# A change to a kernel

A Trainium2 kernel in raw Bass. Each change is traced through the code before it is run; then its result is given, and at the end why.

## The inputs

From the reference program:

~~~python
kernel_name = 'mk_gnn_resnorm_d1_gnn_r8_8547be'
_drawn_inputs = setup_inputs
def setup_inputs(seed: int=0):
    np.random.seed(seed)
    _w = jnp.asarray
    def _rec_inputs():
        import jax
        import jax.numpy as jnp
        _gk = jax.random.key(seed)
        x = -0.0001006 + 1 * jax.random.normal(jax.random.fold_in(_gk, 1), (12500, 96), jnp.float32)
        _s = jax.random.randint(jax.random.fold_in(_gk, 2), (200000,), 0, 12500, jnp.int32)
        _d = jax.random.randint(jax.random.fold_in(_gk, 3), (200000,), 0, 12500, jnp.int32)
        _loop = jnp.arange(12500, dtype=jnp.int32)
        src = jnp.concatenate([_s, _d, _loop])
        dst = jnp.concatenate([_d, _s, _loop])
        _o = jnp.argsort(dst, stable=True)
        src = src[_o]
        dst = dst[_o]
        edge_attr_96 = 5.93493e-05 + 1.00006 * jax.random.normal(jax.random.fold_in(_gk, 11), (412500, 96), jnp.float32)
        return (x, src, dst, edge_attr_96)
    x, src, dst, edge_attr_96 = _rec_inputs()
    def _L0_gnn_setup():
        import jax, jax.numpy as jnp
        import numpy as np
        N_NODES = 6250
        N_EDGES = 100000
        IN_DIM = 96
        NUM_HEADS = 8
        HEAD_DIM = IN_DIM // NUM_HEADS
        key = jax.random.key(seed)
        ks = jax.random.split(key, 11)
        s = 1.0 / np.sqrt(IN_DIM)
        return {'x': jax.random.normal(ks[0], (N_NODES, IN_DIM), dtype=jnp.float32), 'edge_index': jax.random.randint(ks[1], (2, N_EDGES), 0, N_NODES, dtype=jnp.int64), 'edge_attr': jax.random.normal(ks[2], (N_EDGES, IN_DIM), dtype=jnp.float32), 'Wq': jax.random.normal(ks[3], (IN_DIM, IN_DIM), dtype=jnp.float32) * s, 'bq': jax.random.normal(ks[4], (IN_DIM,), dtype=jnp.float32) * s, 'Wk': jax.random.normal(ks[5], (IN_DIM, IN_DIM), dtype=jnp.float32) * s, 'bk': jax.random.normal(ks[6], (IN_DIM,), dtype=jnp.float32) * s, 'We': jax.random.normal(ks[7], (IN_DIM, IN_DIM), dtype=jnp.float32) * s, 'be': jax.random.normal(ks[8], (IN_DIM,), dtype=jnp.float32) * s, 'Wv': jax.random.normal(ks[9], (IN_DIM, IN_DIM), dtype=jnp.float32) * s, 'bv': jax.random.normal(ks[10], (IN_DIM,), dtype=jnp.float32) * s}
    _L0_gnn_all = _L0_gnn_setup()
    _L0_gnn_in = {k: v for k, v in _L0_gnn_all.items() if k in ('Wq', 'bq', 'Wk', 'bk', 'We', 'be', 'Wv', 'bv')}
    del _L0_gnn_all
    return {'x': x, 'src': src, 'dst': dst, 'edge_attr_96': edge_attr_96, 'L0_gnn_Wq': _L0_gnn_in['Wq'], 'L0_gnn_bq': _L0_gnn_in['bq'], 'L0_gnn_Wk': _L0_gnn_in['Wk'], 'L0_gnn_bk': _L0_gnn_in['bk'], 'L0_gnn_We': _L0_gnn_in['We'], 'L0_gnn_be': _L0_gnn_in['be'], 'L0_gnn_Wv': _L0_gnn_in['Wv'], 'L0_gnn_bv': _L0_gnn_in['bv']}
def setup_inputs(seed=0):
    import zlib
    import numpy as np
    out = dict(_drawn_inputs(seed))
    spreads = {}
    factors = {}
    for name, (base, spread) in spreads.items():
        noise = np.random.default_rng([zlib.crc32(name.encode()), seed]).standard_normal(out[name].shape)
        drawn = base * np.exp(spread * noise) if base else spread * noise
        out[name] = jnp.asarray(drawn.astype(out[name].dtype))
    for name, factor in factors.items():
        out[name] = (out[name] * factor).astype(out[name].dtype)
    return out
~~~

## The kernel

This version passes the check below. Parts that the changes do not touch are left out, as marked.

~~~python
from contextlib import ExitStack
import concourse.bass as bass
from concourse import mybir
ALU = mybir.AluOpType
ACT = mybir.ActivationFunctionType
AX_X = mybir.AxisListType.X
F32 = mybir.dt.float32
BF16 = mybir.dt.bfloat16
I32 = mybir.dt.int32
I16 = mybir.dt.int16
P = 128
HEADS = 8
G = 4
CHUNK = P * G
WIN = 32
WIN_SHIFT = 5
PARTS = 3
SUM_LAG = 5
DEPTH = 4
OUT_RING = 8
TURN_DST = 9
SQ = 32
SEL = WIN * PARTS
SEL_READ = 106
RING = 8
HALF = RING // 2
EA_RING = 16
EA_GROUP = 4
EA_AHEAD = EA_RING - 1
IDX_RING = 16
IDX_GROUP = 4
IDX_AHEAD = 8
NP = 125
NP16 = 112
BATCH = 4
NOWHERE = -1.0e6
def at_least(engine, sem, value):
    if not (isinstance(value, int) and value <= 0):
        engine.wait_ge(sem, value)
def run_steps(engine, step, chunks, lag, round_values=None, lead=0, unroll=RING, ahead=0):
    rounds = (chunks - 1 - ahead) // unroll
    for s in range(-lead, unroll):
        step(s, s % unroll, None)
    with engine.Fori(1, rounds) as i:
        values = [None] * unroll if round_values is None else round_values(i)
        for u in range(unroll):
            step(i * unroll + u, u, values[u])
    for s in range(rounds * unroll, chunks + lag):
        step(s, s % unroll, None)
# ... lines 50 to 58 left out
def gnn_kernel(nc, x, src, dst, edge_attr, Wq, bq, Wk, bk, We, be, Wv, bv, out):
    N, D = x.shape
    E = src.shape[0]
    HD = D // HEADS
    DA = D + 1
    DZ = D + HEADS
    C = (E + CHUNK - 1) // CHUNK
    FULL = E // CHUNK
    DUP = C * CHUNK - E
    NQ = 115
    NJ = FULL // NQ
    TILES = N // NP
    N_PAD = (N + WIN + P - 1) // P * P
    QSCALE = float(HD) ** -0.5
    EPS_LN = 1e-5
    assert NQ * NJ == FULL and FULL == C - 1 and NP * TILES == N
    BATCHES = TILES // BATCH
# ... lines 76 to 78 left out
    kv_dram = nc.dram_tensor("kv_table", (N, 2 * D), F32)
    q_dram = nc.dram_tensor("q_table", (N_PAD * PARTS, D), BF16)
    dst16_dram = nc.dram_tensor("dst_by_chunk", (C * CHUNK,), I16)
    base_dram = nc.dram_tensor("chunk_base", (C,), I32)
    extra_dram = nc.dram_tensor("chunk_extra_windows", (C,), I32)
    with ExitStack() as ctx:
        def sb(name, shape, dt=F32):
            return ctx.enter_context(nc.sbuf_tensor(name, shape, dt))
        def sem(name):
            return ctx.enter_context(nc.semaphore(name))
        iota_i = sb("iota_i", [P, P], I32)
        part_i = sb("part_i", [P, 1], I32)
        iota = sb("iota", [P, P])
# ... lines 92 to 97 left out
        kv_mem = sb("kv_mem", [P, RING * G * 2 * D])
        kv = kv_mem[:, :].rearrange("p (c g d) -> p c g d", g=G, d=2 * D)
# ... lines 100 to 104 left out
        dst16 = ea_mem[0:NQ, NJ * CHUNK:NJ * CHUNK * 3 // 2].bitcast(I16)
        q_out = ea_mem[:, NJ * CHUNK * 3 // 2:NJ * CHUNK * 3 // 2 + 2 * BATCH * PARTS * D].bitcast(BF16).rearrange(
            "p (u j k d) -> p u j k d", j=BATCH, k=PARTS, d=D)
        q_rest = sb("q_rest", [P, 2, BATCH, D])
        zero = sb("zero", [P, 1])
        pad_rows = sb("pad_rows", [N_PAD - N, PARTS * D], BF16)
        accT = sb("accT", [P, N_PAD])
        xT = accT[0:DA, 0:N]
        spare = sb("spare", [P, NJ * CHUNK])
        dst_nat = spare[0:NQ, 0:NJ * CHUNK]
        dst16_end = sb("dst16_end", [1, CHUNK], I16)
        dst_end_row = sb("dst_end_row", [1, CHUNK], I32)
        dst_end = sb("dst_end", [P, G], I32)
        src_end = sb("src_end", [P, G], I32)
        lohi = sb("lohi", [P, 4, NJ])
        lohi_i = sb("lohi_i", [P, 4, NJ], I32)
        lohi_end = sb("lohi_end", [1, 4])
        lohi_end_i = sb("lohi_end_i", [1, 4], I32)
        base_tab = sb("base_tab", [1, C], I32)
# ... lines 124 to 126 left out
        minus_id = sb("minus_id", [SEL, C])
        rel = sb("rel", [P, C * G])
        src_tab = sb("src_tab", [P, C * G])
        dst_b = sb("dst_b", [SEL, RING, CHUNK], I16)
        q_win = sb("q_win", [SEL_READ, RING, D], BF16)
        src_idx = sb("src_idx", [P, IDX_RING, G], I32)
        eaT = sb("eaT", [DA, DEPTH, CHUNK])
        away = sb("away", [SEL, CHUNK], BF16)
        ohT = sb("ohT", [SEL, DEPTH, CHUNK], BF16)
        oh = sb("oh", [P, DEPTH, G, WIN])
        kqe = sb("kqe", [P, G, D])
        raw_score = sb("raw_score", [P, G * HEADS])
        score = sb("score", [P, 2, G * HEADS])
        msg = sb("msg", [P, DEPTH, G, DZ])
        f_node_id = sb("f_node_id", [SEL, 1])
        f_ohT = sb("f_ohT", [SEL, CHUNK], BF16)
        f_rel = sb("f_rel", [P, G])
        f_oh = sb("f_oh", [P, G, WIN])
        x_res = spare[:, 0:4 * BATCH * D].rearrange("p (u j d) -> p u j d", j=BATCH, d=D)
        y = kv_mem[:, 0:OUT_RING * BATCH * D].rearrange("p (u j d) -> p u j d", j=BATCH, d=D)
        z_inv = sb("z_inv", [P, 2, BATCH, HEADS])
# ... lines 148 to 153 left out
        bank = [ctx.enter_context(nc.psum_tensor(f"bank{i}", [P, 512], F32)) for i in range(8)]
        e_ps = [bank[i][:, 0:G * D] for i in range(DEPTH)]
        sum_ps = [bank[i][0:DZ, G * D:G * D + WIN] for i in range(DEPTH)]
        q_ps = bank[DEPTH:2 * DEPTH]
# ... lines 158 to 170 left out
        ends_in = sem("ends_in")
# ... lines 172 to 190 left out
        dst16_made = sem("dst16_made")
        dst16_stored = sem("dst16_stored")
# ... lines 193 to 199 left out
        dst_b_in = [sem(f"dst_b_in{i}") for i in range(2)]
# ... lines 201 to 204 left out
        kv_in = [sem(f"kv_in{i}") for i in range(RING)]
        pe_step = sem("pe_step")
        ea_turned = sem("ea_turned")
        away_done = sem("away_done")
        ohT_built = sem("ohT_built")
        kq_done = sem("kq_done")
        kqe_done = sem("kqe_done")
        heads_summed = sem("heads_summed")
        score_ready = sem("score_ready")
        exp_done = sem("exp_done")
        oh_built = sem("oh_built")
        msg_ready = sem("msg_ready")
        acc_added = sem("acc_added")
        f_ea_in = sem("f_ea_in")
# ... lines 219 to 258 left out
        NODE_PARTS = [(0, NP16), (NP16, NP)]
        def landed_half(engine, c, u):
            if isinstance(c, int):
                engine.wait_ge(dst_b_in[u // HALF], 16 * (c // RING + 1))
            else:
                engine.wait_ge(dst_b_in[u // HALF], (c - u) * (16 // RING) + 16)
        def landed(engine, sems, c, u, per_load):
            if isinstance(c, int):
                engine.wait_ge(sems[u], per_load * (c // RING + 1))
            else:
                engine.wait_ge(sems[u], (c - u) * (per_load // RING) + per_load)
        IN_TAB = "these tables hold a chunk's least destination and how many further windows it has"
        def load_bases(engine, first):
            return nc.values_load_multi_w_load_instructions(
                base_tab[0:1, bass.ds(first, RING)], engines=(engine.engine,), min_val=0, max_val=N - 1,
                skip_runtime_bounds_check_because=IN_TAB)[1]
        def taken(engine, sem, value=1):
            engine.wait_ge(sem, value)
            engine.sem_clear(sem)
# ... lines 278 to 288 left out
        def wait_all(engine, sems):
            for u in range(4):
                engine.wait_ge(sems[u], 32 * ((BATCHES - u + 3) // 4))
# ... lines 292 to 297 left out
        def load_edges(engine, s, g):
            count = min(EA_GROUP, C - s) if isinstance(s, int) else EA_GROUP
            whole = count - 1 if isinstance(s, int) and s + count == C else count
            parts = [(s * CHUNK, g * EA_GROUP, whole)] + ([(E - CHUNK, g * EA_GROUP + whole, 1)] if whole < count else [])
            for edge, slot, chunks in parts:
                for k in range(0, D, SQ):
                    engine.dma_start(ea[k:k + SQ, slot:slot + chunks, :].rearrange("i c (b f) -> i (c b) f", f=SQ),
                                     edge_attr[bass.ds(edge, chunks * CHUNK), k:k + SQ].rearrange(
                                         "(b i) f -> i b f", i=SQ)).then_inc(ea_in[g], 16)
        def landed_edges(engine, c, u):
            if isinstance(c, int):
                last = c // EA_GROUP == (C - 1) // EA_GROUP
                engine.wait_ge(ea_in[u // EA_GROUP], 16 * (D // SQ) * (c // EA_RING + (2 if last else 1)))
            else:
                engine.wait_ge(ea_in[u // EA_GROUP], (c - u) * (16 * (D // SQ) // EA_RING) + 16 * (D // SQ))
        def load_destinations(engine, s, h):
            count = min(HALF, C - s) if isinstance(s, int) else HALF
            engine.dma_start(dst_b[:, h * HALF:h * HALF + count, :], dst16_dram[bass.ds(s * CHUNK, count * CHUNK)].rearrange(
                "(a c r) -> a c r", a=1, c=count).to_broadcast((SEL, count, CHUNK))).then_inc(dst_b_in[h], 16)
        def load_x(engine, b, h):
            for lo, hi in NODE_PARTS:
                engine.dma_start(x_in[lo:hi, h, :, :], x_t[lo:hi, bass.ds(b * BATCH, BATCH), :]).then_inc(x_in_landed[h], 16)
        block = ctx.enter_context(nc.Block())
        @block.sync
        def _(sp):
# ... lines 323 to 338 left out
            def load_queries(u, base):
                sp.dma_start(q_win[:, u, :], q_dram[bass.ds(base * PARTS, SEL_READ), :]).then_inc(q_win_in[u], 16)
            def half_round(s, h, bases):
                sp.wait_ge(pe_step, s - HALF)
                sp.sem_inc(loads_allowed, 1)
                for k in range(min(HALF, C - s) if isinstance(s, int) else HALF):
                    base = sp.value_load(base_tab[0:1, bass.ds(s + k, 1)], min_val=0, max_val=N - 1) if bases is None else bases[k]
                    load_queries(h * HALF + k, base)
            sp.wait_ge(src_turned, NJ)
            load_edges(sp, 0, 0)
            sp.wait_ge(dst16_stored, 32)
            load_edges(sp, EA_GROUP, 1)
            for h in range(2):
                load_destinations(sp, h * HALF, h)
            def store_queries(b, u):
                sp.wait_ge(q_parts_ready, b + 1)
                for lo, hi in NODE_PARTS:
                    sp.dma_start(q_t[lo:hi, bass.ds(b * BATCH, BATCH), :, :], q_out[lo:hi, u, :, :, :]).then_inc(q_stored[u], 16)
            run_batches(sp, store_queries, BATCHES, 0)
            sp.wait_ge(tabs_in, 48)
            sp.wait_ge(pad_stored, 16)
            wait_all(sp, q_stored)
            first_bases = load_bases(sp, 0)
            for u in range(RING):
                load_queries(u, first_bases[u])
            for g in range(2, EA_RING // EA_GROUP):
                load_edges(sp, g * EA_GROUP, g)
            rounds = (C - 1) // RING
            with sp.Fori(1, rounds) as i:
# ... lines 368 to 376 left out
            def further(c, extra):
                base = sp.value_load(base_tab[0:1, bass.ds(c, 1)], min_val=0, max_val=N - 1)
                first_edge = first_edge_of(c)
                for k in range(0, D, SQ):
                    sp.dma_start(ea[k:k + SQ, 0, :].rearrange("i (b f) -> i b f", f=SQ),
                                 edge_attr[bass.ds(first_edge, CHUNK), k:k + SQ].rearrange("(b i) f -> i b f", i=SQ)).then_inc(f_ea_in, 16)
                sp.dma_start(dst_b[:, 0, :], dst16_dram[bass.ds(c * CHUNK, CHUNK)].rearrange(
                    "(a r) -> a r", a=1).to_broadcast((SEL, CHUNK))).then_inc(f_dst_in, 16)
                sp.dma_start(q_win[0:SEL, 0, :], q_dram[bass.ds(base * PARTS, SEL), :]).then_inc(f_q_win_in, 16)
                with sp.Fori(0, extra) as j:
                    taken(sp, f_load_go)
                    row = within(base + (j + 1) * WIN)
                    sp.dma_start(q_win[0:SEL, 0, :], q_dram[bass.ds(row * PARTS, SEL), :]).then_inc(f_q_win_in, 16)
                taken(sp, f_chunk_done)
            def load_res(b, u):
# ... lines 392 to 411 left out
        def _(pool):
# ... lines 413 to 417 left out
            pool.wait_ge(iota_made, 3)
            nc.gpsimd.memset(xT[D:DA, 0:4 * BATCH * NP], 1.0).then_inc(ones_ready, 1)
            for lo, hi in ((0, NP16), (NP16, NQ)):
                pool.dma_start(dst_nat[lo:hi, :].bitcast(I32), dst[lo * NJ * CHUNK:hi * NJ * CHUNK].rearrange(
                    "(q r) -> q r", q=hi - lo)).then_inc(dst_in, 16)
            pool.dma_start(dst_end_row[:, :], dst[E - CHUNK:E].rearrange("(a r) -> a r", a=1)).then_inc(ends_in, 16)
            pool.dma_start(dst_end[:, :], dst[E - CHUNK:E].rearrange("(g p) -> p g", g=G), allow_slow_non_contiguous=True).then_inc(ends_in, 16)
            for lo, hi in ((0, NP16), (NP16, NQ)):
                pool.dma_start(src_nat[lo:hi, :].bitcast(I32), src[lo * NJ * CHUNK:hi * NJ * CHUNK].rearrange(
# ... lines 427 to 437 left out
            pool.wait_ge(dst_in, 32)
            nc.gpsimd.tensor_copy(dst_nat, dst_nat.bitcast(I32)).then_inc(dst_float, 1)
            pool.wait_ge(dst_float, 1)
            nc.gpsimd.tensor_copy(dst16, dst_nat).then_inc(dst16_made, 1)
            pool.wait_ge(dst16_made, 1)
            pool.wait_ge(ends_in, 32)
            nc.gpsimd.tensor_copy(dst16_end[:, :], dst_end_row[:, :]).then_inc(dst16_made, 1)
            pool.wait_ge(dst16_made, 2)
            pool.dma_start(dst16_dram[0:FULL * CHUNK].rearrange("(q r) -> q r", q=NQ), dst16).then_inc(dst16_stored, 16)
            pool.dma_start(dst16_dram[FULL * CHUNK:C * CHUNK].rearrange("(a r) -> a r", a=1), dst16_end[:, :]).then_inc(dst16_stored, 16)
            pool.wait_ge(src_in, 32)
            nc.gpsimd.tensor_copy(src_nat, src_nat.bitcast(I32)).then_inc(src_float, 1)
            pool.wait_ge(range_ready, 1)
            pool.dma_start(base_dram[0:FULL].rearrange("(q j) -> q j", j=NJ), lohi_i[0:NQ, 0, :]).then_inc(range_stored, 16)
            pool.dma_start(extra_dram[0:FULL].rearrange("(q j) -> q j", j=NJ), lohi_i[0:NQ, 3, :]).then_inc(range_stored, 16)
            pool.dma_start(base_dram[FULL:C].rearrange("(a r) -> a r", a=1), lohi_end_i[:, 0:1]).then_inc(range_stored, 16)
            pool.dma_start(extra_dram[FULL:C].rearrange("(a r) -> a r", a=1), lohi_end_i[:, 3:4]).then_inc(range_stored, 16)
            pool.wait_ge(range_stored, 64)
# ... lines 456 to 459 left out
            def step(s, u, _):
                slot = u % RING
                at_least(pool, msg_ready, s - RING + 1)
                if u % IDX_GROUP == 0:
                    pool.wait_ge(src_copied, s + IDX_GROUP if not isinstance(s, int) else min(s + IDX_GROUP, C))
                pool.sem_inc(slots_taken, 1)
                for g in range(G):
                    pool.indirect_dma_start(kv[:, slot, g, :], None, kv_dram[:, :],
                                            bass.IndirectOffsetOnAxis(ap=src_idx[:, u, g:g + 1], axis=0)
                                            ).then_inc(kv_in[slot], 16)
# ... lines 470 to 476 left out
            def further(c, extra):
                pool.sem_inc(f_looked, 1)
# ... lines 479 to 494 left out
        def _(pe):
# ... lines 496 to 549 left out
            pe.wait_ge(w_e_in, 32)
            pe.wait_ge(ones_ready, 3)
            def step(s, u, _):
                n, v, w = s - SUM_LAG, u % DEPTH, (u - SUM_LAG) % DEPTH
                projecting = not isinstance(s, int) or s < C
                summing = not isinstance(s, int) or n >= 0
                if projecting:
                    pe.wait_ge(ea_turned, s + 1)
                    for g in range(G):
                        nc.tensor.matmul(e_ps[v][:, g * D:(g + 1) * D], eaT[:, v, g * P:(g + 1) * P],
                                         w_e[:, :], start=True, stop=True)
                    pe.wait_ge(ohT_built, s + 1)
                    landed(pe, q_win_in, s, u, 16)
                    for g in range(G):
                        last = nc.tensor.matmul(q_ps[v][:, g * D:(g + 1) * D], ohT[:, v, g * P:(g + 1) * P], q_win[0:SEL, u, :],
                                                start=(g == 0), stop=(g == G - 1), skip_group_check=True)
                else:
                    pe.wait_ge(acc_added, n - DEPTH + 1)
                    pe.wait_ge(msg_ready, n + 1)
                if summing:
                    for g in range(G):
                        last = nc.tensor.matmul(sum_ps[v], msg[:, w, g, :], oh[:, w, g, :],
                                                start=(g == 0), stop=(g == G - 1), skip_group_check=True)
                last.then_inc(pe_step, 1)
            run_steps(pe, step, C, SUM_LAG)
            def further(c, extra):
                def add_queries(first):
                    taken(pe, f_ohT_built)
                    taken(pe, f_q_win_in, 16)
                    for g in range(G):
                        last = nc.tensor.matmul(q_ps[0][:, g * D:(g + 1) * D], f_ohT[:, g * P:(g + 1) * P], q_win[0:SEL, 0, :],
                                                start=first and g == 0, stop=(g == G - 1), skip_group_check=True)
                    last.then_inc(f_q_added, 1)
                taken(pe, f_turned)
                for g in range(G):
                    last = nc.tensor.matmul(e_ps[0][:, g * D:(g + 1) * D], eaT[:, 0, g * P:(g + 1) * P], w_e[:, :],
                                            start=True, stop=True)
                last.then_inc(f_e_ready, 1)
                add_queries(True)
                with pe.Fori(0, extra) as j:
                    add_queries(False)
                taken(pe, f_msg_ready)
                with pe.Fori(0, extra) as j:
                    taken(pe, f_oh_built)
                    for g in range(G):
                        last = nc.tensor.matmul(sum_ps[1], msg[:, 0, g, :], f_oh[:, g, :],
                                                start=(g == 0), stop=(g == G - 1))
                    last.then_inc(f_sums_ready, 1)
                    taken(pe, f_acc_added)
                pe.sem_inc(f_chunk_done, 1)
                pe.sem_inc(f_chunk_done_act, 1)
# ... lines 601 to 613 left out
        def _(act):
# ... lines 615 to 640 left out
            def query_batch(b, u):
# ... lines 642 to 650 left out
                if not isinstance(b, int) or b >= 1:
                    act.wait_ge(q_first_off, b)
                    nc.scalar.copy(q_out[0:NP, (u - 1) % 4, :, 1, :], q_rest[0:NP, (u - 1) % 2, :, :]).then_inc(q_second, 1)
            act.wait_ge(zero_set, 1)
            run_batches(act, query_batch, BATCHES, 1, 1)
            act.wait_ge(node_id_ready, 1)
            def step(s, u, _):
                m, t, v = s - 1, s + DEPTH, u % DEPTH
                if not isinstance(s, int) or s >= 0:
                    act.wait_ge(pe_step, s + 1)
                if not isinstance(s, int) or 0 <= m < C:
                    act.wait_ge(score_ready, m + 1)
                    nc.scalar.activation(msg[:, (u - 1) % DEPTH, :, D:DZ],
                                         score[:, (u - 1) % 2, :].rearrange("p (g h) -> p g h", g=G), ACT.Exp).then_inc(exp_done, 1)
                if not isinstance(s, int) or t < C:
                    w = (u + DEPTH) % RING
                    if w % HALF == 0:
                        landed_half(act, t, w)
                    at_least(act, ohT_built, t)
                    nc.scalar.activation(away[:, :], dst_b[:, w, :], ACT.Abs,
                                         bias=minus_id[:, bass.ds(t, 1)]).then_inc(away_done, 1)
                    act.wait_ge(away_done, t + 1)
                    nc.scalar.activation(ohT[:, v, :], away[:, :], ACT.Relu, bias=1.0, scale=-1.0).then_inc(ohT_built, 1)
                    if w % HALF == HALF - 1 and (not isinstance(t, int) or t + HALF + 1 < C):
                        load_destinations(act, t + HALF + 1, w // HALF)
                if u % IDX_GROUP == 0 and (not isinstance(s, int) or s >= 0):
                    copy_sources(s + IDX_AHEAD, (u + IDX_AHEAD) % IDX_RING)
                if u % EA_GROUP == 1 and (not isinstance(s, int) or 0 <= s and s + EA_AHEAD < C):
                    act.wait_ge(ea_turned, s + EA_AHEAD - EA_RING + EA_GROUP)
                    load_edges(act, s + EA_AHEAD, (u + EA_AHEAD) % EA_RING // EA_GROUP)
            run_steps(act, step, C, 1, lead=DEPTH, unroll=IDX_RING, ahead=EA_AHEAD + EA_GROUP)
            def further(c, extra):
                taken(act, f_score_ready)
                nc.scalar.activation(msg[:, 0, :, D:DZ], score[:, 0, :].rearrange("p (g h) -> p g h", g=G),
                                     ACT.Exp).then_inc(f_exp_done, 1)
                taken(act, f_chunk_done_act)
# ... lines 687 to 706 left out
        def _(dve):
# ... lines 708 to 716 left out
            dve.wait_ge(w_kvq_in, 16 * 6)
            nc.vector.tensor_scalar(w_kvq[:, 2 * D:3 * D], w_kvq[:, 2 * D:3 * D], QSCALE, None, ALU.mult).then_inc(w_q_scaled, 1)
            rows = dst_nat.rearrange("q (j r) -> q j r", j=NJ)
            dve.wait_ge(dst_float, 1)
            nc.vector.tensor_reduce(lohi[0:NQ, 0, :], rows, AX_X, ALU.min).then_inc(range_step, 1)
            nc.vector.tensor_reduce(lohi[0:NQ, 1, :], rows, AX_X, ALU.max).then_inc(range_step, 1)
            dve.wait_ge(ends_in, 32)
            nc.vector.tensor_reduce(lohi_end[:, 0:1], dst_end_row[:, :], AX_X, ALU.min).then_inc(range_step, 1)
            nc.vector.tensor_reduce(lohi_end[:, 1:2], dst_end_row[:, :], AX_X, ALU.max).then_inc(range_step, 1)
            dve.wait_ge(range_step, 4)
            nc.vector.tensor_copy(lohi_i[0:NQ, 0, :], lohi[0:NQ, 0, :]).then_inc(range_step, 1)
            nc.vector.tensor_tensor(lohi_i[0:NQ, 2, :], lohi[0:NQ, 1, :], lohi[0:NQ, 0, :], ALU.subtract).then_inc(range_step, 1)
            nc.vector.tensor_copy(lohi_end_i[:, 0:1], lohi_end[:, 0:1]).then_inc(range_step, 1)
            nc.vector.tensor_tensor(lohi_end_i[:, 2:3], lohi_end[:, 1:2], lohi_end[:, 0:1], ALU.subtract).then_inc(range_step, 1)
            dve.wait_ge(range_step, 8)
            nc.vector.tensor_scalar(lohi_i[0:NQ, 3, :], lohi_i[0:NQ, 2, :], WIN_SHIFT, None, ALU.logical_shift_right).then_inc(range_step, 1)
# ... lines 733 to 775 left out
            def step(s, u, base):
                a, m, n, t = s, s - 1, s - SUM_LAG, s + DEPTH
                ua, um, v = u % RING, (u - 1) % RING, u % DEPTH
                scores = not isinstance(s, int) or 0 <= a < C
                messages = not isinstance(s, int) or 0 <= m < C
                sums = not isinstance(s, int) or n >= 0
                if not isinstance(s, int) or s >= 0:
                    dve.wait_ge(pe_step, a + 1)
                if scores:
                    landed(dve, kv_in, a, ua, 16 * G)
                    at_least(dve, heads_summed, a)
                    nc.vector.tensor_tensor(kqe[:, :, :], kv[:, ua, :, 0:D],
                                            q_ps[v][:, 0:G * D].rearrange("p (g d) -> p g d", g=G), ALU.mult).then_inc(kq_done, 1)
                if messages:
                    nc.vector.tensor_tensor(oh[:, um % DEPTH, :, :], iota[:, 0:WIN].unsqueeze(1).to_broadcast((P, G, WIN)),
                                            rel[:, bass.ds(m * G, G)].unsqueeze(2).to_broadcast((P, G, WIN)),
                                            ALU.is_equal).then_inc(oh_built, 1)
                if scores:
                    dve.wait_ge(kq_done, a + 1)
                    nc.vector.tensor_tensor(kqe[:, :, :], kqe[:, :, :],
                                            e_ps[v].rearrange("p (g d) -> p g d", g=G), ALU.mult).then_inc(kqe_done, 1)
                if messages:
                    dve.wait_ge(exp_done, m + 1)
                    nc.vector.tensor_tensor(msg[:, um % DEPTH, :, 0:D].rearrange("p g (h d) -> p g h d", d=HD),
                                            kv[:, um, :, D:2 * D].rearrange("p g (h d) -> p g h d", d=HD),
                                            msg[:, um % DEPTH, :, D:DZ].unsqueeze(3).to_broadcast((P, G, HEADS, HD)),
                                            ALU.mult).then_inc(msg_ready, 1)
                if scores:
                    dve.wait_ge(kqe_done, a + 1)
                    at_least(dve, score_ready, a)
                    nc.vector.tensor_reduce(raw_score[:, :], kqe[:, :, :].rearrange("p g (h d) -> p (g h) d", d=HD),
                                            AX_X, ALU.add).then_inc(heads_summed, 1)
                if sums:
                    if base is None:
                        base = dve.value_load(base_tab[0:1, bass.ds(n, 1)], min_val=0, max_val=N - 1)
                    at_least(dve, acc_added, n)
                    acc = accT[0:DZ, bass.ds(base, WIN)]
                    nc.vector.tensor_tensor(acc, sum_ps[v], acc, ALU.add).then_inc(acc_added, 1)
                if scores:
                    dve.wait_ge(heads_summed, a + 1)
                    at_least(dve, exp_done, a - 1)
                    nc.vector.tensor_scalar(score[:, ua % 2, :], raw_score[:, :], -5.0, 5.0, ALU.max, ALU.min).then_inc(score_ready, 1)
                if not isinstance(s, int) or t < C:
                    w = (u + DEPTH) % EA_RING
                    if w % EA_GROUP == 0:
                        landed_edges(dve, t, w)
                    nc.vector.transpose(eaT[0:D, v, :], ea[:, w, :]).then_inc(ea_turned, 1)
            run_steps(dve, step, C, SUM_LAG, lambda i: [base for k in range(2) for base in load_bases(dve, i * EA_RING + k * RING - SUM_LAG)],
                      lead=DEPTH, unroll=EA_RING, ahead=DEPTH)
            def further(c, extra):
                base = dve.value_load(base_tab[0:1, bass.ds(c, 1)], min_val=0, max_val=N - 1)
                def find_queries():
                    taken(dve, f_id_set)
                    nc.vector.tensor_tensor(f_ohT[:, :], dst_b[:, 0, :], f_node_id[:, 0:1].to_broadcast((SEL, CHUNK)),
                                            ALU.is_equal).then_inc(f_ohT_built, 1)
                    taken(dve, f_q_added)
                nc.vector.tensor_scalar(f_node_id[:, :], minus_id[:, bass.ds(c, 1)], -1.0, None, ALU.mult).then_inc(f_id_set, 1)
                taken(dve, f_ea_in, 16 * (D // SQ))
                nc.vector.transpose(eaT[0:D, 0, :], ea[:, 0, :]).then_inc(f_turned, 1)
                taken(dve, f_dst_in, 16)
                find_queries()
                with dve.Fori(0, extra) as j:
                    dve.sem_inc(f_load_go, 1)
                    nc.vector.tensor_scalar(f_node_id[:, :], f_node_id[:, :], float(WIN), None, ALU.add).then_inc(f_id_set, 1)
                    find_queries()
                dve.wait_ge(f_kv_in, (c + 1) * (16 * G))
                nc.vector.tensor_tensor(kqe[:, :, :], kv[:, 0, :, 0:D],
                                        q_ps[0][:, 0:G * D].rearrange("p (g d) -> p g d", g=G), ALU.mult).then_inc(f_kq_done, 1)
                taken(dve, f_kq_done)
                taken(dve, f_e_ready)
                nc.vector.tensor_tensor(kqe[:, :, :], kqe[:, :, :],
                                        e_ps[0].rearrange("p (g d) -> p g d", g=G), ALU.mult).then_inc(f_kqe_done, 1)
                taken(dve, f_kqe_done)
                nc.vector.tensor_reduce(raw_score[:, :], kqe[:, :, :].rearrange("p g (h d) -> p (g h) d", d=HD),
                                        AX_X, ALU.add).then_inc(f_heads_summed, 1)
                taken(dve, f_heads_summed)
                nc.vector.tensor_scalar(score[:, 0, :], raw_score[:, :], -5.0, 5.0, ALU.max, ALU.min).then_inc(f_score_ready, 1)
                taken(dve, f_exp_done)
                nc.vector.tensor_tensor(msg[:, 0, :, 0:D].rearrange("p g (h d) -> p g h d", d=HD),
                                        kv[:, 0, :, D:2 * D].rearrange("p g (h d) -> p g h d", d=HD),
                                        msg[:, 0, :, D:DZ].unsqueeze(3).to_broadcast((P, G, HEADS, HD)),
                                        ALU.mult).then_inc(f_msg_ready, 1)
                nc.vector.tensor_copy(f_rel[:, :], rel[:, bass.ds(c * G, G)]).then_inc(f_rel_set, 1)
                taken(dve, f_rel_set)
                with dve.Fori(0, extra) as j:
                    nc.vector.tensor_scalar(f_rel[:, :], f_rel[:, :], float(-WIN), None, ALU.add).then_inc(f_rel_set, 1)
                    taken(dve, f_rel_set)
                    nc.vector.tensor_tensor(f_oh[:, :, :], iota[:, 0:WIN].unsqueeze(1).to_broadcast((P, G, WIN)),
                                            f_rel[:, :].unsqueeze(2).to_broadcast((P, G, WIN)),
                                            ALU.is_equal).then_inc(f_oh_built, 1)
                    taken(dve, f_sums_ready)
                    acc = accT[0:DZ, bass.ds(within(base + (j + 1) * WIN), WIN)]
                    nc.vector.tensor_tensor(acc, sum_ps[1], acc, ALU.add).then_inc(f_acc_added, 1)
            further_pass(dve, further)
            def output(b, u):
# ... lines 871 to 908 left out
_INS = ['x', 'src', 'dst', 'edge_attr_96', 'L0_gnn_Wq', 'L0_gnn_bq', 'L0_gnn_Wk', 'L0_gnn_bk',
        'L0_gnn_We', 'L0_gnn_be', 'L0_gnn_Wv', 'L0_gnn_bv']
def kernel(**inputs):
# ... lines 912 to 917 left out
    for name in _INS:
        a = _np.ascontiguousarray(inputs[name])
        arrays[f"in_{name}_dram"] = a
        args.append(nc.dram_tensor(f"in_{name}_dram", a.shape, _mybir.dt.from_np(a.dtype), kind="ExternalInput").ap())
    args.append(nc.dram_tensor("out_0_dram", inputs["x"].shape, _mybir.dt.float32, kind="ExternalOutput").ap())
# ... lines 923 to 926 left out
~~~

## The check

Each version is built for the chip and then run in the instruction-level simulator with its race detector on. The run must end, and the outputs must be finite and agree with the reference within bounds. A version can fail by a data race, a semaphore race, a deadlock, NaN or inf, wrong values, a read of memory that it has not written, or a refusal by the build. The simulator fills memory that was never written with NaN and refuses most reads of bytes that still belong to an earlier tile. The race detector takes semaphore waits and drains, with what follows from them, as order. Queue order serves between TensorE's matmuls and transposes, except in the row-tile case below; on another engine it does not order a compute instruction's write after an earlier compute instruction's read, whatever the distance. It also counts as data races, when nothing orders them, two engines on one PSUM bank and 32-partition quadrant, reads included; two matmuls from different row tiles of one tiling mode into one bank and quadrant; and two Pool instructions in which different Q7 cores both read or both write the same 16 partitions, the cores being counted from each operand's start partition. A wait on an engine's compute instruction covers its earlier compute instructions. Most reads of SBUF or PSUM bytes last written under another tensor's name are refused, padding included.

## Change 1, to the kernel above

~~~diff
--- before.py
+++ after.py
@@ -17,16 +17,18 @@
 PARTS = 3
 SUM_LAG = 5
 DEPTH = 4
+MSG_RING = 8
 OUT_RING = 8
 TURN_DST = 9
 SQ = 32
 SEL = WIN * PARTS
 SEL_READ = 106
+SEL_LOAD = 102
 RING = 8
 HALF = RING // 2
 EA_RING = 16
-EA_GROUP = 4
-EA_AHEAD = EA_RING - 1
+EA_GROUP = 8
+EA_AHEAD = 12
 IDX_RING = 16
 IDX_GROUP = 4
 IDX_AHEAD = 8
@@ -105,15 +107,17 @@
         dst16 = ea_mem[0:NQ, NJ * CHUNK:NJ * CHUNK * 3 // 2].bitcast(I16)
         q_out = ea_mem[:, NJ * CHUNK * 3 // 2:NJ * CHUNK * 3 // 2 + 2 * BATCH * PARTS * D].bitcast(BF16).rearrange(
             "p (u j k d) -> p u j k d", j=BATCH, k=PARTS, d=D)
-        q_rest = sb("q_rest", [P, 2, BATCH, D])
+        msg_mem = sb("msg_mem", [P, MSG_RING * G * DZ])
+        msg = msg_mem[:, :].rearrange("p (c g f) -> p c g f", g=G, f=DZ)
+        q_rest = msg_mem[:, 0:2 * BATCH * D].rearrange("p (u j d) -> p u j d", j=BATCH, d=D)
         zero = sb("zero", [P, 1])
         pad_rows = sb("pad_rows", [N_PAD - N, PARTS * D], BF16)
         accT = sb("accT", [P, N_PAD])
         xT = accT[0:DA, 0:N]
         spare = sb("spare", [P, NJ * CHUNK])
         dst_nat = spare[0:NQ, 0:NJ * CHUNK]
-        dst16_end = sb("dst16_end", [1, CHUNK], I16)
-        dst_end_row = sb("dst_end_row", [1, CHUNK], I32)
+        dst_end_row = kv_mem[0:1, 12 * BATCH * D:12 * BATCH * D + CHUNK].bitcast(I32)
+        dst16_end = kv_mem[0:1, 12 * BATCH * D + CHUNK:12 * BATCH * D + CHUNK * 3 // 2].bitcast(I16)
         dst_end = sb("dst_end", [P, G], I32)
         src_end = sb("src_end", [P, G], I32)
         lohi = sb("lohi", [P, 4, NJ])
@@ -127,21 +131,20 @@
         minus_id = sb("minus_id", [SEL, C])
         rel = sb("rel", [P, C * G])
         src_tab = sb("src_tab", [P, C * G])
-        dst_b = sb("dst_b", [SEL, RING, CHUNK], I16)
+        dst_b = sb("dst_b", [SEL_LOAD, RING, CHUNK], I16)
         q_win = sb("q_win", [SEL_READ, RING, D], BF16)
         src_idx = sb("src_idx", [P, IDX_RING, G], I32)
         eaT = sb("eaT", [DA, DEPTH, CHUNK])
-        away = sb("away", [SEL, CHUNK], BF16)
-        ohT = sb("ohT", [SEL, DEPTH, CHUNK], BF16)
+        away = sb("away", [SEL, 2, CHUNK], BF16)
+        ohT = sb("ohT", [SEL, MSG_RING, CHUNK], BF16)
         oh = sb("oh", [P, DEPTH, G, WIN])
         kqe = sb("kqe", [P, G, D])
         raw_score = sb("raw_score", [P, G * HEADS])
         score = sb("score", [P, 2, G * HEADS])
-        msg = sb("msg", [P, DEPTH, G, DZ])
         f_node_id = sb("f_node_id", [SEL, 1])
-        f_ohT = sb("f_ohT", [SEL, CHUNK], BF16)
+        f_ohT = away[:, 0, :]
         f_rel = sb("f_rel", [P, G])
-        f_oh = sb("f_oh", [P, G, WIN])
+        f_oh = oh[:, 0, :, :]
         x_res = spare[:, 0:4 * BATCH * D].rearrange("p (u j d) -> p u j d", j=BATCH, d=D)
         y = kv_mem[:, 0:OUT_RING * BATCH * D].rearrange("p (u j d) -> p u j d", j=BATCH, d=D)
         z_inv = sb("z_inv", [P, 2, BATCH, HEADS])
@@ -212,7 +215,6 @@
         heads_summed = sem("heads_summed")
         score_ready = sem("score_ready")
         exp_done = sem("exp_done")
-        oh_built = sem("oh_built")
         msg_ready = sem("msg_ready")
         acc_added = sem("acc_added")
         f_ea_in = sem("f_ea_in")
@@ -313,7 +315,7 @@
         def load_destinations(engine, s, h):
             count = min(HALF, C - s) if isinstance(s, int) else HALF
             engine.dma_start(dst_b[:, h * HALF:h * HALF + count, :], dst16_dram[bass.ds(s * CHUNK, count * CHUNK)].rearrange(
-                "(a c r) -> a c r", a=1, c=count).to_broadcast((SEL, count, CHUNK))).then_inc(dst_b_in[h], 16)
+                "(a c r) -> a c r", a=1, c=count).to_broadcast((SEL_LOAD, count, CHUNK))).then_inc(dst_b_in[h], 16)
         def load_x(engine, b, h):
             for lo, hi in NODE_PARTS:
                 engine.dma_start(x_in[lo:hi, h, :, :], x_t[lo:hi, bass.ds(b * BATCH, BATCH), :]).then_inc(x_in_landed[h], 16)
@@ -345,9 +347,8 @@
                     base = sp.value_load(base_tab[0:1, bass.ds(s + k, 1)], min_val=0, max_val=N - 1) if bases is None else bases[k]
                     load_queries(h * HALF + k, base)
             sp.wait_ge(src_turned, NJ)
+            sp.wait_ge(dst16_stored, 32)
             load_edges(sp, 0, 0)
-            sp.wait_ge(dst16_stored, 32)
-            load_edges(sp, EA_GROUP, 1)
             for h in range(2):
                 load_destinations(sp, h * HALF, h)
             def store_queries(b, u):
@@ -361,7 +362,7 @@
             first_bases = load_bases(sp, 0)
             for u in range(RING):
                 load_queries(u, first_bases[u])
-            for g in range(2, EA_RING // EA_GROUP):
+            for g in range(1, EA_RING // EA_GROUP):
                 load_edges(sp, g * EA_GROUP, g)
             rounds = (C - 1) // RING
             with sp.Fori(1, rounds) as i:
@@ -380,7 +381,7 @@
                 for k in range(0, D, SQ):
                     sp.dma_start(ea[k:k + SQ, 0, :].rearrange("i (b f) -> i b f", f=SQ),
                                  edge_attr[bass.ds(first_edge, CHUNK), k:k + SQ].rearrange("(b i) f -> i b f", i=SQ)).then_inc(f_ea_in, 16)
-                sp.dma_start(dst_b[:, 0, :], dst16_dram[bass.ds(c * CHUNK, CHUNK)].rearrange(
+                sp.dma_start(dst_b[0:SEL, 0, :], dst16_dram[bass.ds(c * CHUNK, CHUNK)].rearrange(
                     "(a r) -> a r", a=1).to_broadcast((SEL, CHUNK))).then_inc(f_dst_in, 16)
                 sp.dma_start(q_win[0:SEL, 0, :], q_dram[bass.ds(base * PARTS, SEL), :]).then_inc(f_q_win_in, 16)
                 with sp.Fori(0, extra) as j:
@@ -420,7 +421,7 @@
             for lo, hi in ((0, NP16), (NP16, NQ)):
                 pool.dma_start(dst_nat[lo:hi, :].bitcast(I32), dst[lo * NJ * CHUNK:hi * NJ * CHUNK].rearrange(
                     "(q r) -> q r", q=hi - lo)).then_inc(dst_in, 16)
-            pool.dma_start(dst_end_row[:, :], dst[E - CHUNK:E].rearrange("(a r) -> a r", a=1)).then_inc(ends_in, 16)
+            pool.dma_start(dst_end_row, dst[E - CHUNK:E].rearrange("(a r) -> a r", a=1)).then_inc(ends_in, 16)
             pool.dma_start(dst_end[:, :], dst[E - CHUNK:E].rearrange("(g p) -> p g", g=G), allow_slow_non_contiguous=True).then_inc(ends_in, 16)
             for lo, hi in ((0, NP16), (NP16, NQ)):
                 pool.dma_start(src_nat[lo:hi, :].bitcast(I32), src[lo * NJ * CHUNK:hi * NJ * CHUNK].rearrange(
@@ -441,10 +442,10 @@
             nc.gpsimd.tensor_copy(dst16, dst_nat).then_inc(dst16_made, 1)
             pool.wait_ge(dst16_made, 1)
             pool.wait_ge(ends_in, 32)
-            nc.gpsimd.tensor_copy(dst16_end[:, :], dst_end_row[:, :]).then_inc(dst16_made, 1)
+            nc.gpsimd.tensor_copy(dst16_end, dst_end_row).then_inc(dst16_made, 1)
             pool.wait_ge(dst16_made, 2)
             pool.dma_start(dst16_dram[0:FULL * CHUNK].rearrange("(q r) -> q r", q=NQ), dst16).then_inc(dst16_stored, 16)
-            pool.dma_start(dst16_dram[FULL * CHUNK:C * CHUNK].rearrange("(a r) -> a r", a=1), dst16_end[:, :]).then_inc(dst16_stored, 16)
+            pool.dma_start(dst16_dram[FULL * CHUNK:C * CHUNK].rearrange("(a r) -> a r", a=1), dst16_end).then_inc(dst16_stored, 16)
             pool.wait_ge(src_in, 32)
             nc.gpsimd.tensor_copy(src_nat, src_nat.bitcast(I32)).then_inc(src_float, 1)
             pool.wait_ge(range_ready, 1)
@@ -550,25 +551,25 @@
             pe.wait_ge(w_e_in, 32)
             pe.wait_ge(ones_ready, 3)
             def step(s, u, _):
-                n, v, w = s - SUM_LAG, u % DEPTH, (u - SUM_LAG) % DEPTH
+                n, v, w = s - SUM_LAG, u % DEPTH, (u - SUM_LAG) % MSG_RING
                 projecting = not isinstance(s, int) or s < C
                 summing = not isinstance(s, int) or n >= 0
                 if projecting:
                     pe.wait_ge(ea_turned, s + 1)
                     for g in range(G):
+                        if g == 1:
+                            pe.wait_ge(ohT_built, s + 1)
                         nc.tensor.matmul(e_ps[v][:, g * D:(g + 1) * D], eaT[:, v, g * P:(g + 1) * P],
                                          w_e[:, :], start=True, stop=True)
-                    pe.wait_ge(ohT_built, s + 1)
                     landed(pe, q_win_in, s, u, 16)
                     for g in range(G):
-                        last = nc.tensor.matmul(q_ps[v][:, g * D:(g + 1) * D], ohT[:, v, g * P:(g + 1) * P], q_win[0:SEL, u, :],
+                        last = nc.tensor.matmul(q_ps[v][:, g * D:(g + 1) * D], ohT[:, u, g * P:(g + 1) * P], q_win[0:SEL, u, :],
                                                 start=(g == 0), stop=(g == G - 1), skip_group_check=True)
                 else:
-                    pe.wait_ge(acc_added, n - DEPTH + 1)
                     pe.wait_ge(msg_ready, n + 1)
                 if summing:
                     for g in range(G):
-                        last = nc.tensor.matmul(sum_ps[v], msg[:, w, g, :], oh[:, w, g, :],
+                        last = nc.tensor.matmul(sum_ps[v], msg[:, w, g, :], oh[:, w % DEPTH, g, :],
                                                 start=(g == 0), stop=(g == G - 1), skip_group_check=True)
                 last.then_inc(pe_step, 1)
             run_steps(pe, step, C, SUM_LAG)
@@ -577,7 +578,7 @@
                     taken(pe, f_ohT_built)
                     taken(pe, f_q_win_in, 16)
                     for g in range(G):
-                        last = nc.tensor.matmul(q_ps[0][:, g * D:(g + 1) * D], f_ohT[:, g * P:(g + 1) * P], q_win[0:SEL, 0, :],
+                        last = nc.tensor.matmul(q_ps[0][:, g * D:(g + 1) * D], away[:, 0, g * P:(g + 1) * P], q_win[0:SEL, 0, :],
                                                 start=first and g == 0, stop=(g == G - 1), skip_group_check=True)
                     last.then_inc(f_q_added, 1)
                 taken(pe, f_turned)
@@ -592,7 +593,7 @@
                 with pe.Fori(0, extra) as j:
                     taken(pe, f_oh_built)
                     for g in range(G):
-                        last = nc.tensor.matmul(sum_ps[1], msg[:, 0, g, :], f_oh[:, g, :],
+                        last = nc.tensor.matmul(sum_ps[1], msg[:, 0, g, :], oh[:, 0, g, :],
                                                 start=(g == 0), stop=(g == G - 1))
                     last.then_inc(f_sums_ready, 1)
                     taken(pe, f_acc_added)
@@ -655,28 +656,23 @@
             run_batches(act, query_batch, BATCHES, 1, 1)
             act.wait_ge(node_id_ready, 1)
             def step(s, u, _):
-                m, t, v = s - 1, s + DEPTH, u % DEPTH
-                if not isinstance(s, int) or s >= 0:
-                    act.wait_ge(pe_step, s + 1)
+                m, t, w = s - 1, s + DEPTH, (u + DEPTH) % RING
                 if not isinstance(s, int) or 0 <= m < C:
                     act.wait_ge(score_ready, m + 1)
-                    nc.scalar.activation(msg[:, (u - 1) % DEPTH, :, D:DZ],
+                    nc.scalar.activation(msg[:, (u - 1) % MSG_RING, :, D:DZ],
                                          score[:, (u - 1) % 2, :].rearrange("p (g h) -> p g h", g=G), ACT.Exp).then_inc(exp_done, 1)
                 if not isinstance(s, int) or t < C:
-                    w = (u + DEPTH) % RING
                     if w % HALF == 0:
                         landed_half(act, t, w)
-                    at_least(act, ohT_built, t)
-                    nc.scalar.activation(away[:, :], dst_b[:, w, :], ACT.Abs,
+                    nc.scalar.activation(away[:, u % 2, :], dst_b[0:SEL, w, :], ACT.Abs,
                                          bias=minus_id[:, bass.ds(t, 1)]).then_inc(away_done, 1)
                     act.wait_ge(away_done, t + 1)
-                    nc.scalar.activation(ohT[:, v, :], away[:, :], ACT.Relu, bias=1.0, scale=-1.0).then_inc(ohT_built, 1)
+                    nc.scalar.activation(ohT[:, w, :], away[:, u % 2, :], ACT.Relu, bias=1.0, scale=-1.0).then_inc(ohT_built, 1)
                     if w % HALF == HALF - 1 and (not isinstance(t, int) or t + HALF + 1 < C):
                         load_destinations(act, t + HALF + 1, w // HALF)
                 if u % IDX_GROUP == 0 and (not isinstance(s, int) or s >= 0):
                     copy_sources(s + IDX_AHEAD, (u + IDX_AHEAD) % IDX_RING)
-                if u % EA_GROUP == 1 and (not isinstance(s, int) or 0 <= s and s + EA_AHEAD < C):
-                    act.wait_ge(ea_turned, s + EA_AHEAD - EA_RING + EA_GROUP)
+                if u % EA_GROUP == EA_AHEAD % EA_GROUP and (not isinstance(s, int) or 0 <= s and s + EA_AHEAD < C):
                     load_edges(act, s + EA_AHEAD, (u + EA_AHEAD) % EA_RING // EA_GROUP)
             run_steps(act, step, C, 1, lead=DEPTH, unroll=IDX_RING, ahead=EA_AHEAD + EA_GROUP)
             def further(c, extra):
@@ -721,8 +717,8 @@
             nc.vector.tensor_reduce(lohi[0:NQ, 0, :], rows, AX_X, ALU.min).then_inc(range_step, 1)
             nc.vector.tensor_reduce(lohi[0:NQ, 1, :], rows, AX_X, ALU.max).then_inc(range_step, 1)
             dve.wait_ge(ends_in, 32)
-            nc.vector.tensor_reduce(lohi_end[:, 0:1], dst_end_row[:, :], AX_X, ALU.min).then_inc(range_step, 1)
-            nc.vector.tensor_reduce(lohi_end[:, 1:2], dst_end_row[:, :], AX_X, ALU.max).then_inc(range_step, 1)
+            nc.vector.tensor_reduce(lohi_end[:, 0:1], dst_end_row, AX_X, ALU.min).then_inc(range_step, 1)
+            nc.vector.tensor_reduce(lohi_end[:, 1:2], dst_end_row, AX_X, ALU.max).then_inc(range_step, 1)
             dve.wait_ge(range_step, 4)
             nc.vector.tensor_copy(lohi_i[0:NQ, 0, :], lohi[0:NQ, 0, :]).then_inc(range_step, 1)
             nc.vector.tensor_tensor(lohi_i[0:NQ, 2, :], lohi[0:NQ, 1, :], lohi[0:NQ, 0, :], ALU.subtract).then_inc(range_step, 1)
@@ -781,52 +777,51 @@
                 sums = not isinstance(s, int) or n >= 0
                 if not isinstance(s, int) or s >= 0:
                     dve.wait_ge(pe_step, a + 1)
-                if scores:
-                    landed(dve, kv_in, a, ua, 16 * G)
-                    at_least(dve, heads_summed, a)
-                    nc.vector.tensor_tensor(kqe[:, :, :], kv[:, ua, :, 0:D],
-                                            q_ps[v][:, 0:G * D].rearrange("p (g d) -> p g d", g=G), ALU.mult).then_inc(kq_done, 1)
                 if messages:
                     nc.vector.tensor_tensor(oh[:, um % DEPTH, :, :], iota[:, 0:WIN].unsqueeze(1).to_broadcast((P, G, WIN)),
                                             rel[:, bass.ds(m * G, G)].unsqueeze(2).to_broadcast((P, G, WIN)),
-                                            ALU.is_equal).then_inc(oh_built, 1)
+                                            ALU.is_equal)
+                if not isinstance(s, int) or 1 <= a <= C:
+                    dve.wait_ge(score_ready, a)
+                elif a > C:
+                    dve.wait_ge(acc_added, n)
+                if sums:
+                    if base is None:
+                        base = dve.value_load(base_tab[0:1, bass.ds(n, 1)], min_val=0, max_val=N - 1)
+                    acc = accT[0:DZ, bass.ds(base, WIN)]
+                    nc.vector.tensor_tensor(acc, sum_ps[v], acc, ALU.add).then_inc(acc_added, 1)
                 if scores:
+                    landed(dve, kv_in, a, ua, 16 * G)
+                    nc.vector.tensor_tensor(kqe[:, :, :], kv[:, ua, :, 0:D],
+                                            q_ps[v][:, 0:G * D].rearrange("p (g d) -> p g d", g=G), ALU.mult).then_inc(kq_done, 1)
                     dve.wait_ge(kq_done, a + 1)
                     nc.vector.tensor_tensor(kqe[:, :, :], kqe[:, :, :],
                                             e_ps[v].rearrange("p (g d) -> p g d", g=G), ALU.mult).then_inc(kqe_done, 1)
                 if messages:
                     dve.wait_ge(exp_done, m + 1)
-                    nc.vector.tensor_tensor(msg[:, um % DEPTH, :, 0:D].rearrange("p g (h d) -> p g h d", d=HD),
+                    nc.vector.tensor_tensor(msg[:, um % MSG_RING, :, 0:D].rearrange("p g (h d) -> p g h d", d=HD),
                                             kv[:, um, :, D:2 * D].rearrange("p g (h d) -> p g h d", d=HD),
-                                            msg[:, um % DEPTH, :, D:DZ].unsqueeze(3).to_broadcast((P, G, HEADS, HD)),
+                                            msg[:, um % MSG_RING, :, D:DZ].unsqueeze(3).to_broadcast((P, G, HEADS, HD)),
                                             ALU.mult).then_inc(msg_ready, 1)
                 if scores:
                     dve.wait_ge(kqe_done, a + 1)
-                    at_least(dve, score_ready, a)
                     nc.vector.tensor_reduce(raw_score[:, :], kqe[:, :, :].rearrange("p g (h d) -> p (g h) d", d=HD),
                                             AX_X, ALU.add).then_inc(heads_summed, 1)
-                if sums:
-                    if base is None:
-                        base = dve.value_load(base_tab[0:1, bass.ds(n, 1)], min_val=0, max_val=N - 1)
-                    at_least(dve, acc_added, n)
-                    acc = accT[0:DZ, bass.ds(base, WIN)]
-                    nc.vector.tensor_tensor(acc, sum_ps[v], acc, ALU.add).then_inc(acc_added, 1)
-                if scores:
-                    dve.wait_ge(heads_summed, a + 1)
-                    at_least(dve, exp_done, a - 1)
-                    nc.vector.tensor_scalar(score[:, ua % 2, :], raw_score[:, :], -5.0, 5.0, ALU.max, ALU.min).then_inc(score_ready, 1)
                 if not isinstance(s, int) or t < C:
                     w = (u + DEPTH) % EA_RING
                     if w % EA_GROUP == 0:
                         landed_edges(dve, t, w)
                     nc.vector.transpose(eaT[0:D, v, :], ea[:, w, :]).then_inc(ea_turned, 1)
+                if scores:
+                    dve.wait_ge(heads_summed, a + 1)
+                    nc.vector.tensor_scalar(score[:, ua % 2, :], raw_score[:, :], -5.0, 5.0, ALU.max, ALU.min).then_inc(score_ready, 1)
             run_steps(dve, step, C, SUM_LAG, lambda i: [base for k in range(2) for base in load_bases(dve, i * EA_RING + k * RING - SUM_LAG)],
                       lead=DEPTH, unroll=EA_RING, ahead=DEPTH)
             def further(c, extra):
                 base = dve.value_load(base_tab[0:1, bass.ds(c, 1)], min_val=0, max_val=N - 1)
                 def find_queries():
                     taken(dve, f_id_set)
-                    nc.vector.tensor_tensor(f_ohT[:, :], dst_b[:, 0, :], f_node_id[:, 0:1].to_broadcast((SEL, CHUNK)),
+                    nc.vector.tensor_tensor(f_ohT, dst_b[0:SEL, 0, :], f_node_id[:, 0:1].to_broadcast((SEL, CHUNK)),
                                             ALU.is_equal).then_inc(f_ohT_built, 1)
                     taken(dve, f_q_added)
                 nc.vector.tensor_scalar(f_node_id[:, :], minus_id[:, bass.ds(c, 1)], -1.0, None, ALU.mult).then_inc(f_id_set, 1)
@@ -860,7 +855,7 @@
                 with dve.Fori(0, extra) as j:
                     nc.vector.tensor_scalar(f_rel[:, :], f_rel[:, :], float(-WIN), None, ALU.add).then_inc(f_rel_set, 1)
                     taken(dve, f_rel_set)
-                    nc.vector.tensor_tensor(f_oh[:, :, :], iota[:, 0:WIN].unsqueeze(1).to_broadcast((P, G, WIN)),
+                    nc.vector.tensor_tensor(f_oh, iota[:, 0:WIN].unsqueeze(1).to_broadcast((P, G, WIN)),
                                             f_rel[:, :].unsqueeze(2).to_broadcast((P, G, WIN)),
                                             ALU.is_equal).then_inc(f_oh_built, 1)
                     taken(dve, f_sums_ready)
~~~

### Trace

1. Hunks in order.
 - Constants: `MSG_RING = 8` and `SEL_LOAD = 102` are new; `EA_GROUP` goes 4→8, `EA_AHEAD` 15→12.
 - SBUF: `msg` and `q_rest` become views of `msg_mem`; `dst_end_row` and `dst16_end` become views of `kv_mem`; `dst_b` has 102 partitions; `away` gets 2 slots, `ohT` 8; `f_ohT`/`f_oh` alias `away` slot 0/`oh` slot 0.
 - `oh_built` is removed.
 - sp: the `dst16_stored` wait precedes the group 0 load; the group 1 load moves after the queries are stored.
 - pool: operand spellings.
 - PE: the `ohT_built` wait sits inside the edge matmuls; indices `ohT[u]`, `msg[w]`, `oh[w % 4]`; the `acc_added` wait goes.
 - ACT: waits on `pe_step`, `ohT_built` and `ea_turned` go; new slots; edge loads come at `u % 8 == 4`.
 - DVE: the step is reordered, with one `score_ready` wait replacing several. The `run_steps` call of DVE is unchanged.

2. Sizes. E = 412500, so C = 806, FULL = 805 = 115 × 7. `kv_mem` has 8·4·192 = 6144 columns; `dst_end_row` takes 4608..5119 and `dst16_end` 5120..5375, inside it. Other views of `kv_mem` there are partly left out. Each is written before its read under the `kv_mem` name (DMA, then `ends_in` 32; the copy, then `dst16_made` 2). SBUF growth is a few KiB (`msg_mem` and `ohT` grow, several tensors go); no total can be formed.

3. sp start. Group 0 is now 8 slots, columns 0..4095 of the edge ring at 512 each. `dst16` starts at 3584, so `sp.wait_ge(dst16_stored, 32)` before the load covers the overlap; `q_out` starts at 5376, beyond it. Group 1 waits for `wait_all(sp, q_stored)`. Closed.

4. ACT: may `away` be overwritten early? Slot `u % 2` was read by Relu of t−2. `act.wait_ge(away_done, t + 1)` one step earlier waited for Abs of t−1, issued after that Relu, and a wait on an engine's compute instruction covers its earlier compute instructions. Closed.

5. ACT `ohT[:, w]`, w = t mod 8, was last read by PE step t−8 = s−4. At s = 4 (t = 8), ACT first waits `score_ready` ≥ 4; DVE's score of chunk 3 follows `pe_step` ≥ 4. PE step 0 is therefore over. Exp into `msg[(s−1) % 8]` overwrites chunk s−9, summed in PE step s−4, covered alike.

6. Edge load without `ea_turned`. At s = 4, u = 4, ACT loads chunks 16..23 over slots 0..7, holding chunks 0..7. ACT holds `score_ready` ≥ 4, the score of chunk 3; DVE now places `transpose` of t = 3+4 = 7 before that score. All eight old chunks are turned. In general s+3 is covered. Closed by the moved transpose.

7. PE. Sum of n = s−5 needs `msg` and `oh` of n, made in DVE step s−4; `ea_turned` ≥ s+1 is the transpose at the end of that same step. Bank s mod 4 was read in DVE step s−4 by the `acc` add and the second multiply, and bank 4 + s mod 4 by the first multiply, all before that transpose. In the tail (s ≥ 806), `msg_ready` ≥ n+1 is issued in DVE step s−4 after the `acc` add, so the removed `acc_added` wait is covered. `oh` slot reuse follows DVE's `pe_step` ≥ a+1, which covers the sum of m−4.

8. DVE. At step a the wait `score_ready` ≥ a covers step a−1's reduce, score and `acc` add, so `kqe`, `raw_score` and `accT` are ordered. `score[a % 2]` was read by exp of a−2; `exp_done` ≥ m+1 = a covers it. At a = 807, `acc_added` ≥ 802 covers n = 0..801. The views `f_ohT` and `f_oh` keep their handshakes; `further_pass` is partly unseen. `q_rest` is read by ACT before the loop, and ACT's `away_done` waits come before the first exp write.

9. `landed_edges` with groups of 8. Each group load is three DMAs (D // SQ = 3), 48 increments. c = 8: static wait 48·(0+1) on `ea_in[1]`. Middle trip, i = 1, u = 12: t = 32, w = 0, wait 32·3 + 48 = 144 = three loads (0, 16, 32). Correct.

10. Does the last group get its larger value? 806 = 100·8 + 6, so the last group starts at chunk 800, slots 0..5, group 0. ACT: `ahead` = 20, rounds = 785 // 16 = 49, so s = 788 (u = 4) is in the unrolled tail with an int `s`. `load_edges(act, 800, 0)` sees count 6, whole 5, and splits: three DMAs for chunks 800..804 and three for chunk 805 from `E - CHUNK`. That is 96 increments. Group 0 had loads 0, 16, …, 784: 50 × 48 = 2400. The final total is 2496.

11. DVE's side: `ahead=DEPTH` gives rounds = (806−1−4) // 16 = 50. The Python tail starts at `rounds * unroll` = 800, so the `Fori` covers i = 1..49, s ≤ 799. Chunk 800 is awaited at s = 796: i = 49, u = 12, t symbolic, w = 0. The `else` branch runs: (800−0)·3 + 48 = 2448, not 2496. The int branch with `(2 if last else 1)` would have given 48·(50+2) = 2496, but no tail step reaches it: s = 800, 801 give w = 4, 5, and neither is a multiple of 8. With the old `EA_GROUP` of 4 the last group began at 804, s = 800, in the tail, so its wait was the int one.

12. What does 2448 order? Six DMAs, 16 increments each, are in flight on `ea_in[0]`; the wait needs 48 above 2400. Different mixtures of the six can meet it: chunk 805's three DMAs could fill part of the count while slots 0..4 are still landing. The Trainium skill's DMA page says DMAs through one engine are not ordered in their completion, and that sharing a semaphore lets a wait pass on another DMA's increments. Issue order on ACT's queue gives no help. The transposes of chunks 800..805 then read `ea` without order after all the writes. No later printed wait on `ea_in[0]` repairs this before them.

13. Weighing. The handshakes of ACT, PE and DVE otherwise close. The fault is the wait for the last edge group in DVE's loop: 2448 where six transfers bring the semaphore to 2496, so different increments can satisfy it. It is fixed by the code on every schedule, and met at the wait itself, ahead of the transposes whose reads it leaves unordered (a data race is the second form). In the simulator the data may well have landed by then, since the load was issued eight steps earlier, so wrong values rank below. The forecast is a semaphore race.

Verdict before the run: it fails with a semaphore race (chance of passing: 5 in 100).

### Result

The version failed with a semaphore race.

~~~text
SemaphoreRace: DVE (I-4767) waits for semaphore $150 ea_in0 >= 2448, which can be met by Activation (I-3474) (incremented it to 2416), Activation (I-3475) (incremented it to 2432), Activation (I-3476) (incremented it to 2448) and also by Activation (I-3477) (incremented it to 2464), Activation (I-3478) (incremented it to 2480), Activation (I-3479) (incremented it to 2496): on hardware the wait may pass after either.
~~~

## Trying a fix

Steps 10 to 12 found this. DVE I-4767 waits on `ea_in0` for 2448; ACT's I-3474 to I-3476 or I-3477 to I-3479 can supply it, ending at 2496. The repair must make s = 796 an int step, so `landed_edges` takes its own last-group branch; DVE's `ahead` decides that.

~~~diff
--- before.py
+++ after.py
@@ -817,5 +817,5 @@
                     nc.vector.tensor_scalar(score[:, ua % 2, :], raw_score[:, :], -5.0, 5.0, ALU.max, ALU.min).then_inc(score_ready, 1)
             run_steps(dve, step, C, SUM_LAG, lambda i: [base for k in range(2) for base in load_bases(dve, i * EA_RING + k * RING - SUM_LAG)],
-                      lead=DEPTH, unroll=EA_RING, ahead=DEPTH)
+                      lead=DEPTH, unroll=EA_RING, ahead=DEPTH + EA_GROUP)
             def further(c, extra):
                 base = dve.value_load(base_tab[0:1, bass.ds(c, 1)], min_val=0, max_val=N - 1)
~~~

With `ahead` 12, rounds = 793 // 16 = 49, so the tail starts at 784 and s = 796 waits for 48·(50+2) = 2496, which needs all six transfers. The wait at s = 788 stays 2400 on `ea_in[1]`. Sixteen more steps are unrolled, each with its own `value_load` of the base; the main risk is register space or a fault in the further pass that the race hid. The handshakes are otherwise unchanged. Chance of passing: 82 in 100.

The patched version passed the check.

The run confirms that the handshakes close in the simulator once DVE's last-group wait asks for the full total; the patched version was not run on a chip. The patch cures the fault with one argument and keeps the groups of eight, the dropped waits and the reordered step. It gives up one trip of DVE's `Fori`: sixteen more steps are unrolled, each with its own `value_load`. The register space feared in the forecast sufficed.

## Why change 1 failed

The deciding rule is the check's: a wait races with an increment that it does not count, that is ordered neither after the wait nor after the increments it counts, and that can meet the wait in place of one of those. The wait for 2448 counts 48 of the 96 increments of six transfers in flight together, and nothing puts the other 48 after either. The Trainium skill's DMA page bears it out for a chip: DMAs in flight on one semaphore can pass a wait before one has landed. A stale transpose is possible there, though the load is issued eight steps earlier (not run). Before the change the last group of four began at 804 and was awaited at s = 800, in the tail.

The trace in hindsight. Step 11 decided it, by finding s = 796 inside the `Fori`; step 10 supplied the other half, the final total. Step 3 rests on the edge ring's layout, whose definition is left out, and step 8 on the partly unseen `further_pass`; step 2 leaves the space total open. The patched version differs only in the `ahead` argument, which settles these doubts for this check, and with them the dropped waits of steps 4 to 8. It settles nothing about the chip.

To carry over. When a change alters the group size or the lookahead of a grouped load whose last group gets a special count, recompute for each engine whether its load of that group or its wait for it still falls in the unrolled tail, where the special case takes effect.
